# Sparse graph attention with gated residual, row normalisation and dense fallback

A Trainium2 kernel in raw Bass, and a series of changes to it. Each change is traced through the code, then its result is given.

The kernel projects keys and values for 8192 nodes in sixteen groups, stores them in DRAM, and then walks 63 node tiles in the order given by `ORDER`. For each tile the sync queue loads four adjacency parts into the five slots of `adj_in`, the scalar engine turns them into `mask`, the tensor engine packs them into words in `ps_w`, and the vector engine turns the words into edge indices two tiles ahead of use. The gpsimd queue gathers the listed rows into `kv`; the vector and scalar engines compute scores, exponentials and weights, the tensor engine sums them in `acc`, and the vector engine applies the gate and the normalisation. Counting semaphores such as `adj_used`, `masked`, `part_packed`, `words_taken`, `q_used` and `var_ready` order the queues, and rings of two, three or five slots let tiles overlap. A separate dense function exists for tiles given in `tile_list`.

## The inputs

The reference program's inputs, by name, type and shape:

~~~text
x: float32 [8192, 128]
adj: float32 [8192, 8192]
L0_gnn_Wq: float32 [128, 128]
L0_gnn_bq: float32 [128]
L0_gnn_Wk: float32 [128, 128]
L0_gnn_bk: float32 [128]
L0_gnn_Wv: float32 [128, 128]
L0_gnn_bv: float32 [128]
L0_gnn_Ws: float32 [128, 128]
L0_gnn_bs: float32 [128]
L0_gnn_Wb: float32 [384, 1]
~~~

## The kernel

This version passes the check below. Parts that the changes do not touch are left out, as marked.

~~~python
import concourse.bass as bass
from concourse import mybir
from contextlib import ExitStack
F32 = mybir.dt.float32
BF16 = mybir.dt.bfloat16
U32 = mybir.dt.uint32
I32 = mybir.dt.int32
ALU = mybir.AluOpType
ACT = mybir.ActivationFunctionType
AX = mybir.AxisListType.X
P = 128
N = 8192
D = 128
H, C = 4, 32
T = N // P
SCALE = float(C) ** -0.5
EPS = 1e-5
MASKED = -1e30
FLOOR = -1e29
TINY = 1e-30
RING = 3
PARTS = 4
PART = N // PARTS
ADJ_RING = PARTS + 1
SLABS = 16
WORD = N // SLABS
SLABS_A_PART = SLABS // PARTS
LEVELS = 3
CODE = 512
BASE = 127 * CODE
USED = -4.0e7
ORDER = [0, 28] + [t for k in range(1, 5) for t in (k, 18 + 2 * k, 19 + 2 * k)] \
    + [t for k in range(15) for t in (5 + k, 29 + k)] + list(range(44, T))
SLOTS = [0, 74, 61, 57, 49, 42, 40, 38, 34, 35, 34, 28, 33, 30, 28, 28, 28, 27, 26, 23, 23, 23, 24, 22, 22, 24, 23, 21,
         23, 21, 21, 19, 21, 21, 19, 17, 20, 21, 21, 18, 20, 19, 17, 22, 18, 19, 19, 17, 19, 16, 19, 22, 21, 17, 16, 21,
         19, 17, 17, 17, 17, 14, 16, 17]
MAX_S = 24
GROUP = 4
GROUPS = T // GROUP
AHEAD = 2
FIRST_PACK = 4
def cap(u):
    return SLOTS[ORDER[u]]
def chunks(u):
    n = -(-cap(u) // MAX_S)
    return [cap(u) // n + (c < cap(u) % n) for c in range(n)]
def n_chunks(u):
    return len(chunks(u))
def chunk_no(u, c):
    return sum(n_chunks(v) for v in range(1, u)) + c
def multi_upto(u):
    return sum(n_chunks(v) > 1 for v in range(1, u + 1))
def first_slot(u, c):
    return sum(chunks(u)[:c])
def kv_slot(u, c):
    return chunk_no(u, c) % RING
def slots_landed(u, c):
    sizes = [s for v in range(1, T) for s in chunks(v)]
    g = chunk_no(u, c)
    return 16 * sum(s for k, s in enumerate(sizes[:g + 1]) if k % RING == g % RING)
def part_no(u, h):
    return PARTS * (u - 1) + h
def tail_rounds(width):
    return -(-width // 8)
def gnn_resnorm_kernel(nc, x, adj, Wq, bq, Wk, bk, Wv, bv, Ws, bs, Wb, out):
    outer = ExitStack()
    with outer:
        kv_dram = nc.dram_tensor("kv_rows", (N, 2 * D), F32, kind="Internal").ap()
        def keep(name, shape, dt):
            return outer.enter_context(nc.sbuf_tensor(name, shape, dt))
# ... lines 71 to 85 left out
def sparse_tiles(nc, x, adj, Wq, bq, Wk, bk, Wv, bv, Ws, bs, Wb, kv_dram, ident, gate_w, eps_col, tile_list, n_dense,
                 w_all, b_row, bk_col, bq_col, ones, xT, out):
    ctx = ExitStack()
    with ctx:
        def sb(name, shape, dt):
            return ctx.enter_context(nc.sbuf_tensor("s_" + name, shape, dt))
        def bank(name):
            return ctx.enter_context(nc.psum_tensor("s_" + name, [P, 512], F32))
        def sem(name):
            return ctx.enter_context(nc.semaphore("s_" + name))
# ... lines 96 to 143 left out
        y_out = sb("yout", [P, RING, D], F32)
        edges = sb("edges", [P, T, PARTS], F32)
        unused = sb("unused", [P, T], F32)
        caps = sb("caps", [P, T], F32)
# ... lines 148 to 154 left out
        ps_q = [bank(f"ps_q{i}") for i in range(2)]
        ps_w = [bank(f"ps_w{i}") for i in range(2)]
        e = bank("e")
        ps_f = bank("ps_f")
        ps_t = acc
        ps_kv = [ps_q[0], ps_q[1], e, ps_f]
        weights_in = sem("weights_in")
        x_loaded = [sem(f"x_loaded{i}") for i in range(4)]
        consts = sem("consts")
        bias_spread = sem("bias_spread")
        spread = sem("spread")
        places_ready = sem("places_ready")
        x_turned = sem("x_turned")
        xT_ready = sem("xT_ready")
        kv_summed = sem("kv_summed")
        kv_ready = sem("kv_ready")
        kv_stored = [sem(f"kv_stored{i}") for i in range(RING)]
        adj_loaded = [sem(f"adj_loaded{i}") for i in range(ADJ_RING)]
        adj_used = sem("adj_used")
        masked = sem("masked")
        part_packed = sem("part_packed")
        words_taken = sem("words_taken")
        idx_ready = sem("idx_ready")
        gathered = [sem(f"gathered{i}") for i in range(RING)]
        rows_loaded = [sem(f"rows_loaded{i}") for i in range(RING)]
        q_ready = sem("q_ready")
        r_copied = sem("r_copied")
        q_used = sem("q_used")
        shifted = sem("shifted")
# ... lines 184 to 196 left out
        x_stage = kv[:].rearrange("p a s c -> p (a s c)")
        kv_stage = prod[:].rearrange("p (a j c) -> p a j c", a=RING, j=GROUP)
        POOL_CONSTS = 13 + T
        def need(eng, sem, value):
            if value > 0:
                eng.wait_ge(sem, value)
        def adj_part(u, h):
            return adj[ORDER[u] * P:(ORDER[u] + 1) * P, h * PART:(h + 1) * PART]
        block = ctx.enter_context(nc.Block())
        @block.sync
        def _(sp):
            quarter = GROUPS // 4 * GROUP * P
            def load_part(k):
                u, h = 1 + k // PARTS, k % PARTS
                need(sp, adj_used, k + 1 - ADJ_RING)
                sp.dma_start(adj_in[:, k % ADJ_RING], adj_part(u, h)).then_inc(adj_loaded[k % ADJ_RING], 16)
            for k, w in enumerate((Wk, Wv)):
                sp.dma_start(w_all[:, k * D:(k + 1) * D], w).then_inc(weights_in, 16)
            for k, b in enumerate((bk, bv, bq, bs)):
                sp.dma_start(b_row[0:1, k * D:(k + 1) * D], b.rearrange("(a c) -> a c", a=1)).then_inc(weights_in, 16)
            sp.dma_start(wb_row[:], Wb.rearrange("c a -> a c")).then_inc(weights_in, 16)
            for k in range(4):
                if k == 1:
                    for j in range(PARTS):
                        load_part(j)
                sp.dma_start(x_stage[:, k * 2048:(k + 1) * 2048].rearrange("p (j c) -> p j c", c=D),
                             x[k * quarter:(k + 1) * quarter, :].rearrange("(j p) c -> p j c", p=P)
                             ).then_inc(x_loaded[k], 16)
            for k, w in enumerate((Wq, Ws)):
                sp.dma_start(w_all[:, (2 + k) * D:(3 + k) * D], w).then_inc(weights_in, 16)
            sp.dma_start(bk_col[:], bk.rearrange("(c a) -> c a", a=1)).then_inc(weights_in, 16)
            sp.dma_start(bq_col[:], bq.rearrange("(c a) -> c a", a=1)).then_inc(weights_in, 16)
            def load_rows(u):
                r = u % RING
                sp.dma_start(x_in[:, r], x[ORDER[u] * P:(ORDER[u] + 1) * P, :]).then_inc(rows_loaded[r], 16)
            load_part(ADJ_RING - 1)
            loaded = ADJ_RING
            for g in range(GROUPS):
                sp.wait_ge(kv_ready, 2 * (g + 1))
                row = g * GROUP * P
                sp.dma_start(kv_dram[row:row + GROUP * P, :].rearrange("(j p) c -> p j c", p=P),
                             kv_stage[:, g % RING]).then_inc(kv_stored[g % RING], 16)
                if loaded < PARTS * AHEAD + ADJ_RING - 1:
                    load_part(loaded)
                    loaded += 1
            for u in range(1, 3):
                load_rows(u)
            for u in range(1, T + 1):
                while loaded < min(PARTS * (u + AHEAD) + ADJ_RING - 1, PARTS * (T - 1)):
                    load_part(loaded)
                    loaded += 1
                if u > 1:
                    r = (u - 1) % RING
                    sp.wait_ge(y_ready, u - 1)
                    sp.dma_start(out[ORDER[u - 1] * P:(ORDER[u - 1] + 1) * P, :], y_out[:, r]).then_inc(y_stored[r], 16)
                if u + 2 < T:
                    load_rows(u + 2)
            for r in range(RING):
                sp.wait_ge(y_stored[r], 16 * sum(u % RING == r for u in range(1, T)))
        @block.gpsimd
        def _(pool):
            nc.gpsimd.memset(ident[:], 0.0).then_inc(consts, 1)
            nc.gpsimd.memset(ones[:], 1.0).then_inc(consts, 1)
            nc.gpsimd.memset(eps_col[:], EPS).then_inc(consts, 1)
            nc.gpsimd.memset(place[:], 0.0).then_inc(consts, 1)
            nc.gpsimd.memset(place_w[:], 1.0).then_inc(consts, 1)
            pool.wait_ge(consts, 5)
            nc.gpsimd.affine_select(out=ident[:], in_=ident[:], compare_op=ALU.not_equal, fill=1.0, base=0,
                                    pattern=[[-1, P]], channel_multiplier=1).then_inc(consts, 1)
            pool.wait_ge(consts, 6)
            nc.gpsimd.iota(place_f[64:65, :], pattern=[[0, 2], [-1, WORD // 2]], base=WORD // 2 - 1, channel_multiplier=0,
                           allow_small_or_imprecise_dtypes=True).then_inc(consts, 1)
            pool.wait_ge(consts, 7)
            nc.gpsimd.iota(order[:], pattern=[[-1, T]], base=T, channel_multiplier=0,
                           allow_small_or_imprecise_dtypes=True).then_inc(consts, 1)
            nc.gpsimd.memset(x_stage[:, 8192:], 0.0).then_inc(consts, 1)
            nc.gpsimd.memset(edges[:, 0], 0.0).then_inc(consts, 1)
            nc.gpsimd.memset(unused[:, 0:1], 0.0).then_inc(consts, 1)
            nc.gpsimd.memset(caps[:, 0:1], -1.0).then_inc(consts, 1)
            for t in range(1, T):
                nc.gpsimd.memset(caps[:, t:t + 1], float(SLOTS[t])).then_inc(consts, 1)
            nc.gpsimd.memset(one_col[:], 1.0).then_inc(consts, 1)
            nc.gpsimd.memset(sc[:, 0:H], FLOOR).then_inc(consts, 1)
            last_node = pool.to_reg(N - 1)
            pool.wait_ge(consts, POOL_CONSTS)
            for b in range(RING):
                pool.wait_ge(kv_stored[b], 16 * sum(g % RING == b for g in range(GROUPS)))
            for u in range(1, T):
                pool.wait_ge(idx_ready, u)
                for c, n in enumerate(chunks(u)):
                    need(pool, summed, chunk_no(u, c) + 1 - RING)
                    for s in range(n):
                        col = first_slot(u, c) + s
                        nc.gpsimd.indirect_dma_start(
                            out=kv[:, kv_slot(u, c), s], out_offset=None, in_=kv_dram[:, :],
                            in_offset=bass.IndirectOffsetOnAxis(ap=idx[:, u % RING, col:col + 1], axis=0),
                            bounds_check=last_node, oob_is_err=False).then_inc(gathered[kv_slot(u, c)], 16)
        @block.tensor
        def _(pe):
            def turn_x(g):
                pe.wait_ge(x_loaded[g // 4], 16)
                need(pe, xT_ready, g - 1)
                for j in range(GROUP):
                    k = g * GROUP + j
                    last = nc.tensor.transpose(ps_t[g % 2][:, j * P:(j + 1) * P], x_stage[:, k * D:(k + 1) * D], ident[:])
                last.then_inc(x_turned, 1)
            def project_kv(g):
                pe.wait_ge(xT_ready, g + 1)
                for half in range(2):
                    b = 2 * g + half
                    need(pe, kv_ready, b + 1 - 4)
                    for j in range(2):
                        k = g * GROUP + 2 * half + j
                        last = nc.tensor.matmul(ps_kv[b % 4][:, j * 2 * D:(j + 1) * 2 * D], xT[:, k * P:(k + 1) * P],
                                                w_all[:, 0:2 * D], start=True, stop=True)
                    last.then_inc(kv_summed, 1)
            def pack_part(u, h):
                w, k = ps_w[u % 2], part_no(u, h)
                if h == 0:
                    need(pe, words_taken, u - 2)
                    nc.tensor.matmul(w[:], place_w[:], place[:], start=True, stop=False)
                pe.wait_ge(masked, k + 1)
                for s in range(SLABS_A_PART):
                    slab = h * SLABS_A_PART + s
                    last = nc.tensor.matmul(w[:], bit_w[:, SLABS - 1 - slab], mask[:, k % 2, s * WORD:(s + 1) * WORD],
                                            start=False, stop=(slab == SLABS - 1))
                last.then_inc(part_packed, 1)
            def pack_words(u):
                for h in range(PARTS):
                    pack_part(u, h)
            def project_qr(u):
                t = ORDER[u]
                if u > 2:
                    pe.wait_ge(q_used, u - 2)
                nc.tensor.matmul(ps_q[u % 2][:, 0:2 * D], ones[:], b_row[0:1, 2 * D:4 * D], start=True, stop=False)
                nc.tensor.matmul(ps_q[u % 2][:, 0:2 * D], xT[:, t * P:(t + 1) * P], w_all[:, 2 * D:4 * D], start=False,
                                 stop=True).then_inc(q_ready, 1)
            pe.wait_ge(consts, 6)
            pe.wait_ge(weights_in, 16 * 11)
            turn_x(0)
            pe.wait_ge(bias_spread, 1)
            nc.tensor.matmul(ps_f[:], ones[:], b_row[:], start=True, stop=True)
            nc.tensor.matmul(e[:, 0:2 * D], ones[:], gw_row[:], start=True, stop=True).then_inc(spread, 1)
            pe.wait_ge(places_ready, 1)
            for g in range(GROUPS):
                if g + 1 < GROUPS:
                    turn_x(g + 1)
                project_kv(g)
                k = g - FIRST_PACK
                if 0 <= k < PARTS * AHEAD:
                    pack_part(1 + k // PARTS, k % PARTS)
            pe.wait_ge(kv_ready, 2 * GROUPS)
            project_qr(1)
            for u in range(1, T):
                if u + 1 < T:
                    project_qr(u + 1)
                if u + AHEAD < T:
                    pack_words(u + AHEAD)
                for c, n in enumerate(chunks(u)):
                    pe.wait_ge(weighted, chunk_no(u, c) + 1)
                    for s in range(n):
                        last = nc.tensor.matmul(acc[u % 2][:, c * D:(c + 1) * D], ident[:], kv[:, kv_slot(u, c), s, D:2 * D],
                                                start=(s == 0), stop=(s == n - 1))
                    last.then_inc(summed, 1)
            pe.wait_ge(over_ready, 1)
            nc.tensor.matmul(ps_f[0:1, 0:T], one_col[:], over[:], start=True, stop=True).then_inc(over_summed, 1)
        @block.scalar
        def _(act):
            act.preload_act_table_set("natural_log_exp_and_others")
            def mask_part(u, h):
                k = part_no(u, h)
                act.wait_ge(adj_loaded[k % ADJ_RING], 16 * (k // ADJ_RING + 1))
                need(act, part_packed, k - 1)
                nc.scalar.activation(mask[:, k % 2], adj_in[:, k % ADJ_RING], ACT.Sign).then_inc(adj_used, 1)
                act.drain()
                nc.scalar.activation(mask[:, k % 2], mask[:, k % 2], ACT.Square,
                                     accum_out=edges[:, ORDER[u]:ORDER[u] + 1, h]).then_inc(masked, 1)
            def exp_chunk(u, c):
                w = chunks(u)[c] * H
                act.wait_ge(shifted, chunk_no(u, c) + 1)
                nc.scalar.activation(e[:, 0:w], sc[:, H:H + w], ACT.Exp, scale=SCALE).then_inc(expd, 1)
            def copy_r(u):
                act.wait_ge(q_ready, u)
                nc.scalar.copy(o_r[:, u % RING, D:2 * D], ps_q[u % 2][:, D:2 * D]).then_inc(r_copied, 1)
            def gate_exp(u):
                r = u % RING
                act.wait_ge(z_ready, u)
                nc.scalar.activation(ez[:, r:r + 1], z[:, r:r + 1], ACT.Exp, scale=-1.0).then_inc(ez_ready, 1)
            def spread_of_y(u):
                r = u % RING
                act.wait_ge(var_ready, u)
                nc.scalar.activation(lnv[:], mv[:, r, 1:2], ACT.Ln, bias=eps_col[:])
                act.drain()
                nc.scalar.activation(rstd[:, r:r + 1], lnv[:], ACT.Exp, scale=-0.5).then_inc(rstd_ready, 1)
            act.wait_ge(consts, 3)
            for u in range(1, AHEAD + 1):
                for h in range(PARTS):
                    mask_part(u, h)
            copy_r(1)
            for u in range(1, T + 1):
                if u + AHEAD < T:
                    mask_part(u + AHEAD, 0)
                if u < T:
                    exp_chunk(u, 0)
                if u > 1:
                    gate_exp(u - 1)
                if u + AHEAD < T:
                    mask_part(u + AHEAD, 1)
                if u + 1 < T:
                    copy_r(u + 1)
                if u + AHEAD < T:
                    mask_part(u + AHEAD, 2)
                if u + AHEAD < T:
                    mask_part(u + AHEAD, 3)
                if u > 1:
                    spread_of_y(u - 1)
                if u < T:
                    for c in range(1, n_chunks(u)):
                        exp_chunk(u, c)
                    if n_chunks(u) > 1:
                        r, n = u % RING, n_chunks(u)
                        act.wait_ge(below_ready, multi_upto(u))
                        nc.scalar.activation(share[:, r, 0:n], below[:, r, 0:n], ACT.Exp,
                                             scale=SCALE).then_inc(share_ready, 1)
        @block.vector
        def _(dve):
            def score_chunk(u, c):
                r, b, s = u % RING, kv_slot(u, c), chunks(u)[c]
                if c == 0:
                    dve.wait_ge(r_copied, u)
                dve.wait_ge(gathered[b], slots_landed(u, c))
                part = prod[:, 0:s * D].rearrange("p (s c) -> p s c", c=D)
                last = nc.vector.tensor_tensor(part, kv[:, b, 0:s, 0:D],
                                               ps_q[u % 2][:, 0:D].unsqueeze(1).to_broadcast([P, s, D]), ALU.mult)
                if c == n_chunks(u) - 1:
                    last.then_inc(q_used, 1)
                dve.drain()
                nc.vector.tensor_reduce(raw[:, 0:s * H], part.rearrange("p s (h c) -> p (s h) c", h=H), AX, ALU.add)
                dve.drain()
                sc_sh = sc[:, H:(1 + s) * H].rearrange("p (s h) -> p s h", h=H)
                o = first_slot(u, c)
                nc.vector.scalar_tensor_tensor(
                    out=sc_sh, in0=empty[:, r, o:o + s].unsqueeze(2).to_broadcast([P, s, H]), scalar=MASKED,
                    in1=raw[:, 0:s * H].rearrange("p (s h) -> p s h", h=H), op0=ALU.mult, op1=ALU.add)
                dve.drain()
                nc.vector.tensor_reduce(peak[:, r, c], sc[:, 0:(1 + s) * H].rearrange("p (s h) -> p h s", h=H), AX,
                                        ALU.max)
                dve.drain()
                nc.vector.tensor_tensor(sc_sh, sc_sh, peak[:, r, c].unsqueeze(1).to_broadcast([P, s, H]),
                                        ALU.subtract).then_inc(shifted, 1)
            def weigh_chunk(u, c):
                r, b, s = u % RING, kv_slot(u, c), chunks(u)[c]
                dve.wait_ge(expd, chunk_no(u, c) + 1)
                v = kv[:, b, 0:s, D:2 * D].rearrange("p s (h c) -> p s h c", h=H)
                e_sh = e[:, 0:s * H].rearrange("p (s h) -> p s h", h=H)
                nc.vector.tensor_tensor(v, v, e_sh.unsqueeze(3).to_broadcast([P, s, H, C]), ALU.mult).then_inc(weighted, 1)
                nc.vector.tensor_reduce(dens[:, r, c], e[:, 0:s * H].rearrange("p (s h) -> p h s", h=H), AX, ALU.add)
            def take_words(u):
                w = ps_w[u % 2]
                rounds = tail_rounds(cap(u))
                dve.wait_ge(part_packed, part_no(u, PARTS - 1) + 1)
                nc.vector.max(wtop[:, 0:8], w[:])
                dve.drain()
                for k in range(1, rounds):
                    last = nc.vector.match_replace(words[:], wtop[:, 8 * k - 8:8 * k], w[:] if k == 1 else words[:], USED)
                    if k == 1:
                        last.then_inc(words_taken, 1)
                    dve.drain()
                    nc.vector.max(wtop[:, 8 * k:8 * k + 8], words[:])
                    dve.drain()
            def list_edges(u):
                r, t = u % RING, ORDER[u]
                rounds = tail_rounds(cap(u))
                n = 8 * rounds
                dve.drain()
                nc.vector.tensor_copy(wint[:, 0:n], wtop[:, 0:n])
                dve.drain()
                nc.vector.tensor_scalar(wpos[:, 0:n], wint[:, 0:n], CODE - 1, None, ALU.bitwise_and)
                nc.vector.tensor_scalar(whigh[:, 0:n], wint[:, 0:n], 9, None, ALU.arith_shift_right)
                dve.drain()
                nc.vector.tensor_scalar(wlev[:, 0, 0:n], whigh[:, 0:n], 32768.0, None, ALU.add)
                dve.drain()
                for k in range(1, LEVELS):
                    nc.vector.tensor_scalar(whigh[:, 0:n], wlev[:, k - 1, 0:n].bitcast(I32), 0x7F800000, None,
                                            ALU.bitwise_and)
                    dve.drain()
                    nc.vector.tensor_tensor(wlev[:, k, 0:n], wlev[:, k - 1, 0:n], whigh[:, 0:n].bitcast(F32), ALU.subtract)
                    dve.drain()
                nc.vector.tensor_scalar(wexp[:, :, 0:n], wlev[:, :, 0:n].bitcast(I32), 23, None, ALU.logical_shift_right)
                dve.drain()
                all_cand = cand[:, 0:LEVELS * n]
                nc.vector.scalar_tensor_tensor(out=all_cand.rearrange("p (l n) -> p l n", l=LEVELS), in0=wexp[:, :, 0:n],
                                               scalar=float(CODE),
                                               in1=wpos[:, 0:n].unsqueeze(1).to_broadcast([P, LEVELS, n]),
                                               op0=ALU.mult, op1=ALU.add)
                dve.drain()
                for k in range(rounds):
                    nc.vector.max(top[:, 8 * k:8 * k + 8], all_cand)
                    dve.drain()
                    if k + 1 < rounds:
                        nc.vector.match_replace(all_cand, top[:, 8 * k:8 * k + 8], all_cand, 0.0)
                        dve.drain()
                nc.vector.tensor_scalar(idx[:, r, 0:cap(u)], top[:, 0:cap(u)], -1.0, float(BASE + N - 1), ALU.mult,
                                        ALU.add).then_inc(idx_ready, 1)
                nc.vector.tensor_scalar(empty[:, r, 0:cap(u)], top[:, 0:cap(u)], float(BASE), None, ALU.is_lt)
                dve.drain()
                nc.vector.tensor_reduce(unused[:, t:t + 1], empty[:, r, 0:cap(u)], AX, ALU.add)
            def join_chunks(u):
                r, n = u % RING, n_chunks(u)
                dve.drain()
                nc.vector.tensor_reduce(mtop[:], peak[:, r, 0:n].rearrange("p n h -> p h n"), AX, ALU.max)
                dve.drain()
                nc.vector.tensor_tensor(below[:, r, 0:n], peak[:, r, 0:n], mtop[:].unsqueeze(1).to_broadcast([P, n, H]),
                                        ALU.subtract).then_inc(below_ready, 1)
            def attend(u):
                r, n = u % RING, n_chunks(u)
                sums, total = acc[u % 2][:, 0:D], dens[:, r, 0]
                dve.drain()
                dve.wait_ge(summed, chunk_no(u, n - 1) + 1)
                if n > 1:
                    dve.wait_ge(share_ready, multi_upto(u))
                    w = share[:, r, 0:n]
                    nc.vector.tensor_tensor(parts[:, 0:n].rearrange("p n (h c) -> p (n h) c", h=H),
                                            acc[u % 2][:, 0:n * D].rearrange("p (g c) -> p g c", c=C),
                                            w.rearrange("p n h -> p (n h)").unsqueeze(2).to_broadcast([P, n * H, C]),
                                            ALU.mult)
                    nc.vector.tensor_tensor(dtmp[:, 0:n], dens[:, r, 0:n], w, ALU.mult)
                    dve.drain()
                    nc.vector.tensor_reduce(osum[:], parts[:, 0:n].rearrange("p n c -> p c n"), AX, ALU.add)
                    nc.vector.tensor_reduce(den[:], dtmp[:, 0:n].rearrange("p n h -> p h n"), AX, ALU.add)
                    dve.drain()
                    sums, total = osum[:], den[:]
                nc.vector.tensor_scalar(divisor[:], total, TINY, None, ALU.max)
                dve.drain()
                nc.vector.reciprocal(rden[:], divisor[:])
                dve.drain()
                nc.vector.tensor_tensor(o_r[:, r, 0:D].rearrange("p (c h) -> p h c", h=H),
                                        sums.rearrange("p (h c) -> p h c", h=H),
                                        rden[:].unsqueeze(2).to_broadcast([P, H, C]), ALU.mult)
                dve.drain()
                dve.wait_ge(rows_loaded[r], 16 * ((u - 1) // RING + 1) if r else 16 * (u // RING))
                nc.vector.tensor_tensor_reduce(out=junk[:], in0=o_r[:, r], in1=gate_w[:], scale=1.0, scalar=0.0,
                                               op0=ALU.mult, op1=ALU.add, accum_out=z[:, r:r + 1]).then_inc(z_ready, 1)
                nc.vector.tensor_tensor(diff[:], o_r[:, r, D:2 * D], o_r[:, r, 0:D], ALU.subtract)
                nc.vector.tensor_tensor(base[:], x_in[:, r], o_r[:, r, 0:D], ALU.add)
            def gate(u):
                r = u % RING
                dve.wait_ge(ez_ready, u)
                nc.vector.tensor_scalar(ez[:, r:r + 1], ez[:, r:r + 1], 1.0, None, ALU.add)
                dve.drain()
                nc.vector.reciprocal(beta[:], ez[:, r:r + 1])
                dve.drain()
                nc.vector.scalar_tensor_tensor(out=y[:], in0=diff[:], scalar=beta[:], in1=base[:], op0=ALU.mult,
                                               op1=ALU.add)
                dve.drain()
                nc.vector.bn_stats(stats[:], y[:])
                dve.drain()
                nc.vector.bn_aggr(mv[:, r], stats[:]).then_inc(var_ready, 1)
            def normalize(u):
                r = u % RING
                dve.wait_ge(rstd_ready, u)
                need(dve, y_stored[r], 16 * ((u - 1) // RING))
                nc.vector.tensor_scalar(y_out[:, r], y[:], mv[:, r, 0:1], rstd[:, r:r + 1], ALU.subtract,
                                        ALU.mult).then_inc(y_ready, 1)
            dve.wait_ge(consts, 7)
            for s in range(SLABS):
                nc.vector.tensor_scalar(bit_w[:, s], ident[:], float(CODE << s), None, ALU.mult)
            nc.vector.memset(place[0:1, :], -float(1 << 24))
            nc.vector.memset(place[32:33, 0:WORD // 2], float(WORD // 2))
            nc.vector.tensor_copy(place[64:65, :], place_f[64:65, :]).then_inc(places_ready, 1)
            dve.wait_ge(weights_in, 16 * 11)
            nc.vector.tensor_tensor(gw_row[0:1, 0:D], wb_row[0:1, 0:D], wb_row[0:1, 2 * D:3 * D], ALU.add)
            nc.vector.tensor_tensor(gw_row[0:1, D:2 * D], wb_row[0:1, D:2 * D], wb_row[0:1, 2 * D:3 * D],
                                    ALU.subtract).then_inc(bias_spread, 1)
            def copy_xT(g):
                dve.wait_ge(x_turned, g + 1)
                nc.vector.tensor_copy(xT[:, g * GROUP * P:(g + 1) * GROUP * P], ps_t[g % 2][:]).then_inc(xT_ready, 1)
            def add_kv_bias(g):
                need(dve, kv_stored[g % RING], 16 * (g // RING))
                for half in range(2):
                    b = 2 * g + half
                    dve.wait_ge(kv_summed, b + 1)
                    nc.vector.tensor_tensor(kv_stage[:, g % RING, 2 * half:2 * half + 2],
                                            ps_kv[b % 4][:].rearrange("p (j c) -> p j c", j=2),
                                            b_kv[:].unsqueeze(1).to_broadcast([P, 2, 2 * D]), ALU.add).then_inc(kv_ready, 1)
            copy_xT(0)
            dve.wait_ge(spread, 1)
            nc.vector.tensor_copy(b_kv[:], ps_f[:, 0:2 * D])
            nc.vector.tensor_copy(gate_w[:], e[:, 0:2 * D])
            dve.drain()
            for g in range(GROUPS):
                if g + 1 < GROUPS:
                    copy_xT(g + 1)
                add_kv_bias(g)
                if g == FIRST_PACK + PARTS:
                    take_words(1)
                if g == FIRST_PACK + PARTS + 4:
                    dve.wait_ge(consts, POOL_CONSTS)
                    list_edges(1)
            take_words(2)
            list_edges(2)
            for u in range(1, T + 1):
                n = n_chunks(u) if u < T else 0
                if u < T:
                    score_chunk(u, 0)
                if u > 1:
                    attend(u - 1)
                if u < T:
                    weigh_chunk(u, 0)
                if u > 1:
                    gate(u - 1)
                if u + AHEAD < T:
                    take_words(u + AHEAD)
                if u > 1:
                    normalize(u - 1)
                for c in range(1, n):
                    dve.drain()
                    score_chunk(u, c)
                    if c == 1 and u + AHEAD < T:
                        list_edges(u + AHEAD)
                    weigh_chunk(u, c)
                if n == 1 and u + AHEAD < T:
                    list_edges(u + AHEAD)
                if n > 1:
                    join_chunks(u)
            dve.drain()
            dve.wait_ge(masked, PARTS * (T - 1))
            nc.vector.tensor_reduce(over[:], edges[:], AX, ALU.add)
            dve.drain()
# ... lines 626 to 641 left out
def dense_tiles(nc, x, adj, kv_dram, ident, gate_w, eps_col, tile_list, n_dense, w_all, b_row, bk_col, bq_col, ones, kT,
                out):
    SW = 1024
    SG = N // SW
    EW = 2048
    TW = 512
    TG = N // TW
    ctx = ExitStack()
    with ctx:
        def sb(name, shape, dt):
            return ctx.enter_context(nc.sbuf_tensor(name, shape, dt))
        def ps(name, shape, dt):
            return ctx.enter_context(nc.psum_tensor(name, shape, dt))
        def sem(name):
            return ctx.enter_context(nc.semaphore("d_" + name))
# ... lines 657 to 713 left out
        def count(eng):
            return eng.value_load(n_dense[0:1, 0:1], min_val=1, max_val=T)
        def held(eng, sem, value):
            eng.wait_ge(sem, value)
            eng.sem_inc(turn, 1)
        block = ctx.enter_context(nc.Block())
        @block.sync
        def _(sp):
            n = count(sp)
            with sp.Fori(0, n) as i:
                tile = sp.value_load(tile_list[0:1, bass.ds(i, 1)], min_val=0, max_val=T - 1)
                row = sp.snap(tile * P)
                sp.wait_ge(pen_ready, i)
                sp.dma_start(adj_in[:], adj[bass.ds(row, P), :]).then_inc(adj_loaded, 16)
                sp.wait_ge(y_ready, i)
                sp.dma_start(x_in[:], x[bass.ds(row, P), :]).then_inc(rows_loaded, 16)
                sp.wait_ge(y_ready, i + 1)
                sp.dma_start(out[bass.ds(row, P), :], y_out[:]).then_inc(y_stored, 16)
                sp.wait_ge(y_stored, 16 * i + 16)
                sp.sem_inc(turn, 1)
        @block.tensor
        def _(pe):
            for g in range(N // 512):
                if g > 1:
                    pe.wait_ge(k_ready, g - 1)
                nc.tensor.matmul(ps_s[g % 2][:, 0:512], w_all[:, 0:D], kT[:, g * 512:(g + 1) * 512], start=True,
                                 stop=True).then_inc(k_summed, 1)
            pe.wait_ge(k_ready, N // 512)
            n = count(pe)
            with pe.Fori(0, n) as i:
                pe.wait_ge(rows_loaded, 16 * i + 16)
                nc.tensor.transpose(ps_q[:], x_in[:], ident[:]).then_inc(x_turned, 1)
                pe.wait_ge(xt_ready, i + 1)
                nc.tensor.matmul(ps_q[:], w_all[:, 2 * D:3 * D], xt[:], start=True, stop=True).then_inc(q_summed, 1)
                nc.tensor.matmul(ps_o[:], ones[:], b_row[0:1, 3 * D:4 * D], start=True, stop=False)
                nc.tensor.matmul(ps_o[:], xt[:], w_all[:, 3 * D:4 * D], start=False, stop=True).then_inc(r_summed, 1)
                pe.wait_ge(qT_ready, i + 1)
                pe.wait_ge(r_ready, i + 1)
                def scores(h):
                    for g in range(SG):
                        pe.wait_ge(masked, H * SG * i + (h * SG + g - 1)) if h * SG + g >= 2 else None
                        for k in range(SW // 512):
                            col = g * SW + k * 512
                            last = nc.tensor.matmul(ps_s[g % 2][:, k * 512:(k + 1) * 512], qT[h * C:(h + 1) * C, :],
                                                    kT[h * C:(h + 1) * C, col:col + 512], start=True, stop=True)
                        last.then_inc(scored, 1)
                scores(0)
                for h in range(H):
                    if h + 1 < H:
                        scores(h + 1)
                    if h == 0:
                        pe.wait_ge(v_in, 16)
                    for g in range(TG + 1):
                        step = TG * (H * i + h) + g
                        if g < TG:
                            pe.wait_ge(expd, (N // EW) * (H * i + h) + g * TW // EW + 1)
                            for k in range(TW // P):
                                col = g * TW + k * P
                                last = nc.tensor.transpose(ps_w[g % 2][:, k * P:(k + 1) * P],
                                                           sc[:, h % 2, col:col + P], ident[:])
                            last.then_inc(turned, 1)
                        if g > 0:
                            pe.wait_ge(wT_ready, step)
                            for k in range(TW // P):
                                b = (g - 1) * (TW // P) + k
                                last = nc.tensor.matmul(ps_o[:, h * C:(h + 1) * C],
                                                        wT[:, (g - 1) % 2, k * P:(k + 1) * P],
                                                        v_rows[:, b, h * C:(h + 1) * C], start=(b == 0),
                                                        stop=(b == T - 1))
                            last.then_inc(summed, 1)
                pe.wait_ge(z_ready, i + 1)
                pe.sem_inc(turn, 1)
        @block.scalar
        def _(act):
            act.preload_act_table_set("natural_log_exp_and_others")
            act.wait_ge(adj_loaded, 16)
            act.dma_start(v_rows[:], kv_dram[:, D:2 * D].rearrange("(b p) c -> p b c", p=P)).then_inc(v_in, 16)
            for g in range(N // 512):
                act.wait_ge(k_summed, g + 1)
                nc.scalar.activation(kT[:, g * 512:(g + 1) * 512], ps_s[g % 2][:, 0:512], ACT.Identity,
                                     bias=bk_col[:]).then_inc(k_ready, 1)
            n = count(act)
            with act.Fori(0, n) as i:
                act.wait_ge(x_turned, i + 1)
                nc.scalar.copy(xt[:], ps_q[:]).then_inc(xt_ready, 1)
                act.wait_ge(q_summed, i + 1)
                nc.scalar.activation(qT[:], ps_q[:], ACT.Identity, bias=bq_col[:]).then_inc(qT_ready, 1)
                act.wait_ge(r_summed, i + 1)
                nc.scalar.copy(o_r[:, D:2 * D], ps_o[:]).then_inc(r_ready, 1)
                for h in range(H):
                    act.wait_ge(shift_ready, H * i + h + 1)
                    for k in range(N // EW):
                        part = sc[:, h % 2, k * EW:(k + 1) * EW]
                        nc.scalar.activation(part, part, ACT.Exp, bias=shift[:, h:h + 1], scale=SCALE,
                                             accum_out=dsum[:, h, k:k + 1]).then_inc(expd, 1)
                    for g in range(TG):
                        step = TG * (H * i + h) + g
                        act.wait_ge(turned, step + 1)
                        if h or g >= 2:
                            act.wait_ge(summed, step - 1)
                        nc.scalar.copy(wT[:, g % 2], ps_w[g % 2][:]).then_inc(wT_ready, 1)
                act.wait_ge(z_ready, i + 1)
                nc.scalar.activation(ez[:], z[:], ACT.Exp, scale=-1.0).then_inc(ez_ready, 1)
                act.wait_ge(var_ready, i + 1)
                nc.scalar.activation(lnv[:], mv[:, 1:2], ACT.Ln, bias=eps_col[:])
                act.drain()
                nc.scalar.activation(rstd[:], lnv[:], ACT.Exp, scale=-0.5).then_inc(rstd_ready, 1)
        @block.vector
        def _(dve):
            n = count(dve)
            with dve.Fori(0, n) as i:
                dve.wait_ge(adj_loaded, 16 * i + 16)
                nc.vector.tensor_scalar(pen[:], adj_in[:], 0.0, MASKED, ALU.is_equal, ALU.mult).then_inc(pen_ready, 1)
                dve.drain()
                for h in range(H):
                    for g in range(SG):
# ... lines 830 to 832 left out
                        nc.vector.tensor_tensor_reduce(
                            out=sc[:, h % 2, g * SW:(g + 1) * SW], in0=ps_s[g % 2][:], in1=pen[:, g * SW:(g + 1) * SW],
                            scale=1.0, scalar=FLOOR, op0=ALU.add, op1=ALU.max,
                            accum_out=gmax[:, h, g:g + 1]).then_inc(masked, 1)
                    dve.drain()
                    nc.vector.tensor_reduce(z[:], gmax[:, h], AX, ALU.max)
# ... lines 839 to 874 left out
_INS = ['x', 'adj', 'L0_gnn_Wq', 'L0_gnn_bq', 'L0_gnn_Wk', 'L0_gnn_bk', 'L0_gnn_Wv', 'L0_gnn_bv', 'L0_gnn_Ws',
        'L0_gnn_bs', 'L0_gnn_Wb']
def kernel(**inputs):
# ... lines 878 to 883 left out
    for name in _INS:
        a = _np.ascontiguousarray(inputs[name])
        arrays[f"in_{name}"] = a
        args.append(nc.dram_tensor(f"in_{name}", a.shape, _mybir.dt.from_np(a.dtype), kind="ExternalInput").ap())
    args.append(nc.dram_tensor("out_rows", (8192, 128), _mybir.dt.float32, kind="ExternalOutput").ap())
# ... lines 889 to 892 left out
~~~

## The check

Each version is built for the chip and then run in the instruction-level simulator with its race detector on. The run must end, and the outputs must be finite and agree with the reference within bounds. A version can fail by a data race (a PSUM bank conflict among them), a semaphore race, a deadlock, NaN or inf, wrong values, a read of memory that it has not written, or a refusal by the build. The simulator fills memory that was never written with NaN and refuses most reads of bytes that still belong to an earlier tile.

## Change 1, to the kernel above

~~~diff
--- before.py
+++ after.py
@@ -395,20 +395,14 @@
             copy_r(1)
             for u in range(1, T + 1):
                 if u + AHEAD < T:
-                    mask_part(u + AHEAD, 0)
+                    for h in range(PARTS):
+                        mask_part(u + AHEAD, h)
+                if u + 1 < T:
+                    copy_r(u + 1)
                 if u < T:
                     exp_chunk(u, 0)
                 if u > 1:
                     gate_exp(u - 1)
-                if u + AHEAD < T:
-                    mask_part(u + AHEAD, 1)
-                if u + 1 < T:
-                    copy_r(u + 1)
-                if u + AHEAD < T:
-                    mask_part(u + AHEAD, 2)
-                if u + AHEAD < T:
-                    mask_part(u + AHEAD, 3)
-                if u > 1:
                     spread_of_y(u - 1)
                 if u < T:
                     for c in range(1, n_chunks(u)):
@@ -588,25 +582,22 @@
                 if g + 1 < GROUPS:
                     copy_xT(g + 1)
                 add_kv_bias(g)
-                if g == FIRST_PACK + PARTS:
-                    take_words(1)
-                if g == FIRST_PACK + PARTS + 4:
-                    dve.wait_ge(consts, POOL_CONSTS)
-                    list_edges(1)
-            take_words(2)
-            list_edges(2)
+            dve.wait_ge(consts, POOL_CONSTS)
+            for u in range(1, AHEAD + 1):
+                take_words(u)
+                list_edges(u)
             for u in range(1, T + 1):
                 n = n_chunks(u) if u < T else 0
                 if u < T:
                     score_chunk(u, 0)
                 if u > 1:
                     attend(u - 1)
+                if u + AHEAD < T:
+                    take_words(u + AHEAD)
+                if u > 1:
+                    gate(u - 1)
                 if u < T:
                     weigh_chunk(u, 0)
-                if u > 1:
-                    gate(u - 1)
-                if u + AHEAD < T:
-                    take_words(u + AHEAD)
                 if u > 1:
                     normalize(u - 1)
                 for c in range(1, n):
~~~

The scalar queue issues all four mask_part calls and copy_r before exp_chunk, and the vector queue runs take_words and gate before weigh_chunk and prepares tiles 1 and 2 after the group loop. Two things are to be checked: whether copy_r(u + 1) writes its o_r slot only after attend(u - 2) has read it, and whether take_words(u + AHEAD) waits only on part_packed counts reachable without weigh_chunk(u, 0).

`copy_r(u + 1)` writes `o_r[:, (u + 1) % RING, D:2 * D]`, and with `RING = 3` that is the slot of tile u - 2. `attend(u - 2)` reads it for `z` and `diff`. Behind it `gate(u - 2)` issues `dve.drain()` several times before `bn_aggr` raises `var_ready` to u - 2, and the Trainium skill's PSUM page states that a drain waits until the engine is idle. The scalar queue waits for that count in `spread_of_y(u - 2)`, one iteration ahead of `copy_r(u + 1)`, so the reads come first.

`take_words(u + AHEAD)` waits for `part_packed` 4u + 8. `pack_words(u + AHEAD)` stands ahead of tile u's `weighted` waits and needs `words_taken` u, raised by `take_words(u)`, and `masked` up to 4u + 8. The four `mask_part` calls, ahead of `exp_chunk(u, 0)`, need `part_packed` 4u + 6 at most and parts up to 4u + 7, whose load needs `adj_used` 4u + 3 from iteration u - 1. None of these counts needs `weigh_chunk(u, 0)`. `gate(u - 1)` needs `gate_exp(u - 1)`, for which `score_chunk` and `attend` have already raised `shifted` and `z_ready`.

Verdict: it passes the check.

Result: the version passed the check.

## Change 2, to the kernel above

~~~diff
--- before.py
+++ after.py
@@ -395,20 +395,14 @@
             copy_r(1)
             for u in range(1, T + 1):
                 if u + AHEAD < T:
-                    mask_part(u + AHEAD, 0)
+                    for h in range(PARTS):
+                        mask_part(u + AHEAD, h)
+                if u + 1 < T:
+                    copy_r(u + 1)
                 if u < T:
                     exp_chunk(u, 0)
                 if u > 1:
                     gate_exp(u - 1)
-                if u + AHEAD < T:
-                    mask_part(u + AHEAD, 1)
-                if u + 1 < T:
-                    copy_r(u + 1)
-                if u + AHEAD < T:
-                    mask_part(u + AHEAD, 2)
-                if u + AHEAD < T:
-                    mask_part(u + AHEAD, 3)
-                if u > 1:
                     spread_of_y(u - 1)
                 if u < T:
                     for c in range(1, n_chunks(u)):
~~~

On the scalar queue, all four mask_part calls and copy_r move ahead of exp_chunk, and spread_of_y follows gate_exp directly. Two things are to be checked: whether the part_packed and adj_loaded waits of mask_part(u + AHEAD, h) can be met before exp_chunk(u, 0) is issued, and whether copy_r(u + 1) writes its o_r slot only after attend(u - 2) has finished reading it.

`mask_part(u + AHEAD, h)` handles part k = 4u + 4 + h and waits for `part_packed` k - 1, at most 4u + 6, and for the load of part k. The load of part 4u + 7 needs `adj_used` 4u + 3, the Sign of `mask_part(u + 1, 2)` from the previous scalar iteration. The sync queue issues it in its iteration u - 1 (in the group loop for u = 1), from u = 4 on behind a wait for `y_ready` u - 3. Count 4u + 6 means `pack_part(u + 2, 1)`. On the tensor queue `pack_words(u + AHEAD)` precedes tile u's `weighted` waits; it needs `words_taken` u, raised by `take_words(u)`, and `project_qr(u + 1)` before it needs `q_used` u - 1. None of these counts comes from `exp_chunk(u, 0)`, so the waits are met.

`copy_r(u + 1)` writes the `o_r` slot (u + 1) % 3, which tile u - 2 used. `attend(u - 2)` reads that slot, and `gate(u - 2)` follows on the vector queue with drains before `bn_aggr` raises `var_ready` to u - 2. `spread_of_y(u - 2)` waits for this count in scalar iteration u - 1, ahead of `copy_r(u + 1)`. The slot is free when it is written.

Verdict: it passes the check.

Result: the version passed the check.

## Change 3, on top of change 1

~~~diff
--- before.py
+++ after.py
@@ -395,14 +395,20 @@
             copy_r(1)
             for u in range(1, T + 1):
                 if u + AHEAD < T:
-                    for h in range(PARTS):
-                        mask_part(u + AHEAD, h)
-                if u + 1 < T:
-                    copy_r(u + 1)
+                    mask_part(u + AHEAD, 0)
                 if u < T:
                     exp_chunk(u, 0)
                 if u > 1:
                     gate_exp(u - 1)
+                if u + AHEAD < T:
+                    mask_part(u + AHEAD, 1)
+                if u + 1 < T:
+                    copy_r(u + 1)
+                if u + AHEAD < T:
+                    mask_part(u + AHEAD, 2)
+                if u + AHEAD < T:
+                    mask_part(u + AHEAD, 3)
+                if u > 1:
                     spread_of_y(u - 1)
                 if u < T:
                     for c in range(1, n_chunks(u)):
~~~

The scalar queue again spreads the four mask_part calls and copy_r around exp_chunk and gate_exp, while the vector queue keeps take_words ahead of gate and weigh_chunk. Two things are to be checked: whether mask_part(u + AHEAD, 3) can be reached while the vector queue waits in take_words(u + AHEAD), and whether spread_of_y(u - 1) waits on a var_ready that gate(u - 1) can raise by then.

`take_words(u + AHEAD)` waits for `part_packed` 4u + 8, which needs `mask_part(u + AHEAD, 3)`. Ahead of that call the scalar queue waits for `shifted` from `score_chunk(u, 0)` and `z_ready` u - 1 from `attend(u - 1)`; both stand before `take_words` on the vector queue. `copy_r(u + 1)` needs `project_qr(u + 1)`, which needs `q_used` u - 1 from the iteration before. The last two `mask_part` calls need `part_packed` 4u + 5 and 4u + 6, and `pack_words(u + AHEAD)` gives these with `words_taken` u, before any `weighted` wait of tile u. Part 4u + 7 is loaded once `adj_used` is 4u + 3, from scalar iteration u - 1. The fourth call is reached while the vector queue waits.

`spread_of_y(u - 1)` stands behind that fourth call and waits for `var_ready` u - 1. With all four parts masked, the tensor queue brings `part_packed` to 4u + 8 and `take_words` ends. `gate(u - 1)` then needs only `ez_ready` u - 1, from `gate_exp(u - 1)`, issued before `mask_part(u + AHEAD, 1)`. `bn_aggr` raises the count, and `normalize(u - 1)` gets its `rstd_ready`.

Verdict: it passes the check.

Result: the version passed the check.

## Change 4, to the kernel above

~~~diff
--- before.py
+++ after.py
@@ -395,7 +395,10 @@
             copy_r(1)
             for u in range(1, T + 1):
                 if u + AHEAD < T:
-                    mask_part(u + AHEAD, 0)
+                    for h in range(PARTS):
+                        mask_part(u + AHEAD, h)
+                if u + 1 < T:
+                    copy_r(u + 1)
                 if u < T:
                     exp_chunk(u, 0)
                 if u > 1:
~~~

The scalar loop gains a run of all four mask_part calls and a copy_r before exp_chunk, and the later mask_part and copy_r calls remain. Two things are to be checked: whether adj_used rises once per part, so that load_part refills an adj_in slot only after its last read, and whether masked rises once per part, so that pack_part reads the mask half that its count stands for.

Before the tile loop the scalar queue signs parts 0 to 7, so `adj_used` reaches 8, and in iteration 1 the added loop signs parts 8 to 11. The sync queue's iteration 1 calls `load_part` for parts 12 to 15. Part 14 goes into slot 14 % 5 = 4 and waits for `adj_used` 10, which the first Sign of part 9 gives. Behind `exp_chunk(1, 0)` the remaining `mask_part(u + AHEAD, 1)` signs part 9 again. It reads slot 4 and waits for `adj_loaded[4]` 32, the second load of that slot. Part 14 is the third load, and nothing orders its write against this read. On a chip the mask of one tile could be made from the adjacency of another.

`masked` stands at 12 after the added loop, and the repeat of part 9 makes it 13. `pack_part(4, 0)` waits for 13, so its count stands for the wrong part. That wait lies in tensor iteration 2 and needs the repeat to have run, so the unordered read of `adj_in` slot 4 is met first.

Verdict: it fails with a data race.

Result: the version failed with a data race.

~~~text
RaceCondition: Single-core race (core 0)
READ(s_adj_in) without proper synchronization with prior op WRITE(s_adj_in) that updates s_adj_loaded4 to 48, but this READ only waited on s_adj_loaded4 >= 32. The prior op is SDMA packets on HWDGE queue of SP (qSPDynamicHW) engines 0,1,2,3,4,5,6,7,8,9,10,11,12,13,14,15 (#44 on engine 0).
Prior Instruction I-125 :  SP DMACopy wait:S[s_adj_used]>=10 out=[dt.float32@s_adj_in_set+8192:[[10240, 128], [1, 2048]]] in=[dt.float32@in_adj_set+22024192:[[8192, 128], [1, 2048]]] queue=qSPDynamicHW mode=Copy oob_is_err=True cce_op=AluOpType.bypass single_packet=False ant_dge_precooked=True  update:S[s_adj_loaded4]+=16
[cut]
~~~

## Change 5, on top of change 2

~~~diff
--- before.py
+++ after.py
@@ -229,7 +229,8 @@
             def load_rows(u):
                 r = u % RING
                 sp.dma_start(x_in[:, r], x[ORDER[u] * P:(ORDER[u] + 1) * P, :]).then_inc(rows_loaded[r], 16)
-            load_part(ADJ_RING - 1)
+            for k in range(ADJ_RING):
+                load_part(k)
             loaded = ADJ_RING
             for g in range(GROUPS):
                 sp.wait_ge(kv_ready, 2 * (g + 1))
~~~

The single load_part(ADJ_RING - 1) call after the weight loads becomes a loop that calls load_part for every k below ADJ_RING. Two things are to be checked: whether each adj_in slot is written only when no earlier load or mask_part read of it is outstanding, and whether each adj_loaded count reaches the value mask_part waits for only when the part of that number has landed.

In the x loop, `load_part(j)` for j = 0 to 3 already starts the loads of parts 0 to 3 into slots 0 to 3. The new loop starts again at k = 0. For it `need(sp, adj_used, k + 1 - ADJ_RING)` gets -4 and issues no wait, and no line between the two calls waits for `adj_loaded[0]`. The second copy into slot 0 is therefore issued while the first may still be writing. Both go through the sync queue, but the Trainium skill's page on DMA bandwidth and descriptors states that the same queue does not order the writes of two DMAs; only a wait on the completion semaphore does. The write over slot 0 is a race, although both copies carry the same bytes.

The counts are wrong as well. Two loads of part 0 bring `adj_loaded[0]` to 32. `mask_part(2, 1)`, part 5, waits for 16 * (5 // 5 + 1) = 32 and can pass before `load_part(5)` has landed, which would harm a chip too. Without the repeat that count needs `load_part(5)`, issued later on the same queue, so the second write of slot 0 is met first.

Verdict: it fails with a data race.

Result: the version failed with a data race.

~~~text
RaceCondition: Single-core race (core 0)
WRITE(s_adj_in) without proper synchronization with prior op WRITE(s_adj_in) that updates s_adj_loaded0 to 16, but this WRITE only waited on s_adj_loaded0 >= 0. Both are SDMA packets (numbered per (queue, engine) ring, over the whole run, in the order their producers registered them): prior is packets on HWDGE queue of SP (qSPDynamicHW) engines 0,1,2,3,4,5,6,7,8,9,10,11,12,13,14,15 (#8 on engine 0); current is packets on HWDGE queue of SP (qSPDynamicHW) engines 0,1,2,3,4,5,6,7,8,9,10,11,12,13,14,15 (#16 on engine 0): same ring (engine 0), but no packet from #8 up to (not including) #16 carries [cut]
[cut]
~~~

## Change 6, on top of change 3

~~~diff
--- before.py
+++ after.py
@@ -21,7 +21,7 @@
 RING = 3
 PARTS = 4
 PART = N // PARTS
-ADJ_RING = PARTS + 1
+ADJ_RING = 5
 SLABS = 16
 WORD = N // SLABS
 SLABS_A_PART = SLABS // PARTS
@@ -38,7 +38,6 @@
 GROUP = 4
 GROUPS = T // GROUP
 AHEAD = 2
-FIRST_PACK = 4
 def cap(u):
     return SLOTS[ORDER[u]]
 def chunks(u):
@@ -168,7 +167,7 @@
         xT_ready = sem("xT_ready")
         kv_summed = sem("kv_summed")
         kv_ready = sem("kv_ready")
-        kv_stored = [sem(f"kv_stored{i}") for i in range(RING)]
+        kv_stored = sem("kv_stored")
         adj_loaded = [sem(f"adj_loaded{i}") for i in range(ADJ_RING)]
         adj_used = sem("adj_used")
         masked = sem("masked")
@@ -206,19 +205,12 @@
         @block.sync
         def _(sp):
             quarter = GROUPS // 4 * GROUP * P
-            def load_part(k):
-                u, h = 1 + k // PARTS, k % PARTS
-                need(sp, adj_used, k + 1 - ADJ_RING)
-                sp.dma_start(adj_in[:, k % ADJ_RING], adj_part(u, h)).then_inc(adj_loaded[k % ADJ_RING], 16)
             for k, w in enumerate((Wk, Wv)):
                 sp.dma_start(w_all[:, k * D:(k + 1) * D], w).then_inc(weights_in, 16)
             for k, b in enumerate((bk, bv, bq, bs)):
                 sp.dma_start(b_row[0:1, k * D:(k + 1) * D], b.rearrange("(a c) -> a c", a=1)).then_inc(weights_in, 16)
             sp.dma_start(wb_row[:], Wb.rearrange("c a -> a c")).then_inc(weights_in, 16)
             for k in range(4):
-                if k == 1:
-                    for j in range(PARTS):
-                        load_part(j)
                 sp.dma_start(x_stage[:, k * 2048:(k + 1) * 2048].rearrange("p (j c) -> p j c", c=D),
                              x[k * quarter:(k + 1) * quarter, :].rearrange("(j p) c -> p j c", p=P)
                              ).then_inc(x_loaded[k], 16)
@@ -226,16 +218,21 @@
                 sp.dma_start(w_all[:, (2 + k) * D:(3 + k) * D], w).then_inc(weights_in, 16)
             sp.dma_start(bk_col[:], bk.rearrange("(c a) -> c a", a=1)).then_inc(weights_in, 16)
             sp.dma_start(bq_col[:], bq.rearrange("(c a) -> c a", a=1)).then_inc(weights_in, 16)
+            def load_part(k):
+                u, h = 1 + k // PARTS, k % PARTS
+                need(sp, adj_used, k + 1 - ADJ_RING)
+                sp.dma_start(adj_in[:, k % ADJ_RING], adj_part(u, h)).then_inc(adj_loaded[k % ADJ_RING], 16)
             def load_rows(u):
                 r = u % RING
                 sp.dma_start(x_in[:, r], x[ORDER[u] * P:(ORDER[u] + 1) * P, :]).then_inc(rows_loaded[r], 16)
-            load_part(ADJ_RING - 1)
+            for k in range(ADJ_RING):
+                load_part(k)
             loaded = ADJ_RING
             for g in range(GROUPS):
                 sp.wait_ge(kv_ready, 2 * (g + 1))
                 row = g * GROUP * P
                 sp.dma_start(kv_dram[row:row + GROUP * P, :].rearrange("(j p) c -> p j c", p=P),
-                             kv_stage[:, g % RING]).then_inc(kv_stored[g % RING], 16)
+                             kv_stage[:, g % RING]).then_inc(kv_stored, 16)
                 if loaded < PARTS * AHEAD + ADJ_RING - 1:
                     load_part(loaded)
                     loaded += 1
@@ -279,8 +276,7 @@
             nc.gpsimd.memset(sc[:, 0:H], FLOOR).then_inc(consts, 1)
             last_node = pool.to_reg(N - 1)
             pool.wait_ge(consts, POOL_CONSTS)
-            for b in range(RING):
-                pool.wait_ge(kv_stored[b], 16 * sum(g % RING == b for g in range(GROUPS)))
+            pool.wait_ge(kv_stored, 16 * GROUPS)
             for u in range(1, T):
                 pool.wait_ge(idx_ready, u)
                 for c, n in enumerate(chunks(u)):
@@ -310,20 +306,18 @@
                         last = nc.tensor.matmul(ps_kv[b % 4][:, j * 2 * D:(j + 1) * 2 * D], xT[:, k * P:(k + 1) * P],
                                                 w_all[:, 0:2 * D], start=True, stop=True)
                     last.then_inc(kv_summed, 1)
-            def pack_part(u, h):
-                w, k = ps_w[u % 2], part_no(u, h)
-                if h == 0:
-                    need(pe, words_taken, u - 2)
-                    nc.tensor.matmul(w[:], place_w[:], place[:], start=True, stop=False)
-                pe.wait_ge(masked, k + 1)
-                for s in range(SLABS_A_PART):
-                    slab = h * SLABS_A_PART + s
-                    last = nc.tensor.matmul(w[:], bit_w[:, SLABS - 1 - slab], mask[:, k % 2, s * WORD:(s + 1) * WORD],
-                                            start=False, stop=(slab == SLABS - 1))
-                last.then_inc(part_packed, 1)
             def pack_words(u):
+                w = ps_w[u % 2]
+                need(pe, words_taken, u - 2)
+                nc.tensor.matmul(w[:], place_w[:], place[:], start=True, stop=False)
                 for h in range(PARTS):
-                    pack_part(u, h)
+                    k = part_no(u, h)
+                    pe.wait_ge(masked, k + 1)
+                    for s in range(SLABS_A_PART):
+                        slab = h * SLABS_A_PART + s
+                        last = nc.tensor.matmul(w[:], bit_w[:, SLABS - 1 - slab], mask[:, k % 2, s * WORD:(s + 1) * WORD],
+                                                start=False, stop=(slab == SLABS - 1))
+                    last.then_inc(part_packed, 1)
             def project_qr(u):
                 t = ORDER[u]
                 if u > 2:
@@ -342,10 +336,9 @@
                 if g + 1 < GROUPS:
                     turn_x(g + 1)
                 project_kv(g)
-                k = g - FIRST_PACK
-                if 0 <= k < PARTS * AHEAD:
-                    pack_part(1 + k // PARTS, k % PARTS)
             pe.wait_ge(kv_ready, 2 * GROUPS)
+            for u in range(1, AHEAD + 1):
+                pack_words(u)
             project_qr(1)
             for u in range(1, T):
                 if u + 1 < T:
@@ -406,10 +399,10 @@
                     copy_r(u + 1)
                 if u + AHEAD < T:
                     mask_part(u + AHEAD, 2)
+                if u > 1:
+                    spread_of_y(u - 1)
                 if u + AHEAD < T:
                     mask_part(u + AHEAD, 3)
-                if u > 1:
-                    spread_of_y(u - 1)
                 if u < T:
                     for c in range(1, n_chunks(u)):
                         exp_chunk(u, c)
@@ -572,7 +565,7 @@
                 dve.wait_ge(x_turned, g + 1)
                 nc.vector.tensor_copy(xT[:, g * GROUP * P:(g + 1) * GROUP * P], ps_t[g % 2][:]).then_inc(xT_ready, 1)
             def add_kv_bias(g):
-                need(dve, kv_stored[g % RING], 16 * (g // RING))
+                need(dve, kv_stored, 16 * (g + 1 - RING))
                 for half in range(2):
                     b = 2 * g + half
                     dve.wait_ge(kv_summed, b + 1)
~~~

The first adjacency loads move after the x loads, tiles 1 and 2 are packed after the group loop, kv_stored becomes one semaphore, and spread_of_y precedes the last mask_part. Two things are to be checked: whether the adj_used waits of load_part inside the group loop can be met before pack_words runs, and whether a kv_stored count proves that the particular kv_stage slot add_kv_bias overwrites has been stored.

In the group loop `load_part(5)`, `load_part(6)` and `load_part(7)` follow the stores of groups 0, 1 and 2 and wait for `adj_used` 1, 2 and 3. The Sign of part 2 waits for `part_packed` 1, and `pack_words(1)` now stands behind `pe.wait_ge(kv_ready, 2 * GROUPS)`, a count of 32. The sync queue stops with three stores issued, `add_kv_bias(6)` waits for `kv_stored` 64 against 48, and `kv_ready` stays at 12. That circle would deadlock at group 6.

An earlier group breaks first. `add_kv_bias(3)` overwrites `kv_stage` slot 0 after waiting for `kv_stored` 16. The stores of groups 0, 1 and 2 stand behind waits for `kv_ready` and, from group 1 on, for `adj_used`, never for one another, so all three can be in flight on this one semaphore. The Trainium skill's page on DMA bandwidth and descriptors states that each engine adds its own increment, so a later DMA's increments can fill an earlier one's count. The value 16 does not prove that group 0 is stored, and on a chip its rows could be overwritten. Group 3 precedes group 6, so this semaphore race is met first.

Verdict: it fails with a semaphore race.

Result: the version failed with a semaphore race.

~~~text
SemaphoreRace: DVE (I-8070) waits for semaphore $113 s_kv_stored >= 16, which can be met by SP (I-73) (incremented it to 16) and also by SP (I-81) (incremented it to 48): on hardware the wait may pass after either.
~~~
